# A change to a kernel

A Trainium2 kernel in raw Bass. Each change is traced through the code before it is run; then its result is given, and at the end why.

## The inputs

The reference program's inputs, by name, type and shape:

~~~text
x: float32 [8, 64, 256, 4]
x_txt: int32 [8, 77]
L0_tok_Wq_w: float32 [64, 64]
L0_tok_Wq_b: float32 [64]
L0_tok_Wk_w: float32 [64, 64]
L0_tok_Wk_b: float32 [64]
L0_tok_Wv_w: float32 [64, 64]
L0_tok_Wv_b: float32 [64]
L0_tok_w_bias: float32 [256, 256]
L0_tok_out_w: float32 [256, 256]
L0_tok_out_b: float32 [256]
L0_tok_ln_g: float32 [256]
L0_tok_ln_b: float32 [256]
L0_tok_local_mask: bool [256, 256]
L0_txt_emb_table: float32 [50257, 64]
L0_txt_conv_w: float32 [3, 64, 64]
L0_txt_conv_b: float32 [64]
L0_txt_spos0: float32 [64, 64]
L0_txt_spos1: float32 [64, 64]
L0_attn_q_proj_weight: float32 [256, 256]
L0_attn_k_proj_weight: float32 [256, 256]
L0_attn_v_proj_weight: float32 [256, 256]
L0_attn_o_proj_weight: float32 [256, 256]
L0_ffn_w_gate: int32 [768, 256]
L0_ffn_w_up: int32 [768, 256]
L0_ffn_w_down: int32 [256, 768]
~~~

## The kernel

This version passes the check below. Parts that the changes do not touch are left out, as marked.

~~~python
from contextlib import ExitStack
import numpy as np
import concourse.bass as bass
from concourse import mybir
B, F, L, H4, D = 8, 64, 256, 4, 64
MODEL = H4 * F
T = 77
S = L + T
HEADS, HD = 16, 16
HIDDEN = 768
P = 128
TILES = [(0, P), (P, P), (2 * P, T)]
KEND = [P, 2 * P, S]
QW = [S, S - P, T]
QOFF = [0, S, 2 * S - P]
PW = sum(QW)
CH = MODEL // P
HC = HIDDEN // P
SB = -(-S // 32)
EPS = 1e-5
PARTS_Q = [0, 1, 2, 0, 1, 0]
PARTS_K = [0, 0, 0, 1, 1, 2]
STK = HD * len(PARTS_Q)
# ... lines 24 to 40 stand in the diff
    i32, u8 = mybir.dt.int32, mybir.dt.uint8
    ALU, ACT, AX = mybir.AluOpType, mybir.ActivationFunctionType, mybir.AxisListType
    ctx = ExitStack()
    with ctx:
        def sb(name, shape, dt=f32):
            return ctx.enter_context(nc.sbuf_tensor(name, shape, dt))
        def sem(name):
            return ctx.enter_context(nc.semaphore(name))
        resid = sb("resid", [P, B, 3, MODEL])
        ident = sb("ident", [P, P])
        identb = sb("identb", [P, P], bf16)
# ... lines 52 to 95 left out
        hn = early(2, MODEL)
        hg = early(2, MODEL)
# ... lines 98 to 101 left out
        mask_sb = sb("mask_sb", [P, 2, L], u8)
        wqkv_sb = sb("wqkv_sb", [P, 3, CH, MODEL])
        wo_sb = sb("wo_sb", [P, 2, MODEL])
        st_a = sb("st_a", [P, 3, 6])
# ... lines 106 to 111 stand in the diff
        rest = sb("rest", [P, 4, S])
        qstack = [sb(f"qstack{p}", [P, HEADS * S], bf16) for p in range(2)]
        kstack = [sb(f"kstack{p}", [P, HEADS * S], bf16) for p in range(2)]
# ... lines 115 to 122 stand in the diff
        scale = sb("scale", [P, SB * 32])
        oh = sb("oh", [P, 4, S])
        OT = sb("OT", [P, 2, S])
        row_mask = sb("row_mask", [P, 2])
        st_f = sb("st_f", [P, 3, 6])
# ... lines 128 to 133 stand in the diff
        tg = late(S)
        ag = late(S)
        hh = late(2, S)
        hTh = late(HC, S, dt=f16)
        hTl = late(HC, S, dt=f16)
        ost = late(3, MODEL)
        wgu_sb = sb("wgu_sb", [P, 2, CH, HIDDEN], f16)
        wd_sb = sb("wd_sb", [P, HC, MODEL], f16)
        stage = probs[:, :, :, :].rearrange("p a b c -> p (a b c)")
        stage_gu = stage[:, 0:2 * CH * HIDDEN].bitcast(i32).rearrange("p (a c n) -> p a c n", a=2, c=CH)
        stage_d = stage[:, 2 * CH * HIDDEN:2 * CH * HIDDEN + HC * MODEL].bitcast(i32) \
            .rearrange("p (c n) -> p c n", c=HC)
# ... lines 146 to 154 stand in the diff
        mixout_mm mix_avg mix_norm mix_rstd att_rstd ffn_rstd hg_ready resid_ready packed
# ... lines 156 to 163 stand in the diff
            return not isinstance(n, int) or n >= k
        def before(n, k):
            return not isinstance(n, int) or n < k
        @block.sync
        def _(sp):
            def load(dst, src, name):
                sp.dma_start(dst, src).then_inc(s[name], 16)
            def load_x(n):
                load(xs[:, :, :], x_mix[bass.ds(n, 1)].rearrange("a p h l -> (a p) h l"), "x_loaded")
# ... lines 173 to 195 left out
            with sp.Fori(1, B) as n:
                sp.wait_ge(s["q_mm"], n)
                load_x(n)
                sp.wait_ge(s["xfb_ready"], n)
                load_xf(n)
            def store_parts(n, par):
                sp.wait_ge(s["part3"], 4 * n + 4)
                sp.wait_ge(s["part2"], 4 * n + 4)
                for qk in range(2):
                    for part in range(3):
                        sp.dma_start(qk_dram[par][qk, part].rearrange("(c p) t -> p c t", p=P),
                                     parts[:, part, 2 * qk:2 * qk + 2, :]).then_inc(s["parts_stored"], 16)
            def load_stacks(n, par, reused=True):
                sp.wait_ge(s["parts_stored"], 96 * (n + 1))
                sp.sem_inc(s["held_sync"], 1)
                if reused:
                    sp.wait_ge(s["st_mm"], 16 * (n - 1))
                for qk, (dst, order) in enumerate([(QS[par], PARTS_Q), (KS[par], PARTS_K)]):
                    for r, part in enumerate(order):
# ... lines 215 to 226 stand in the diff
                for dst, src in ((out[bass.ds(n, 1), 0:L, :].rearrange("a (t p) m -> p (a t) m", p=P),
                                  ost[:, 0:2, :]),
# ... lines 229 to 239 stand in the diff
            load_stacks(0, 0, False)
            step(0, 0)
            step(1, 1)
            with sp.Fori(1, PAIRS) as i:
                step(2 * i, 0)
                step(2 * i + 1, 1)
            step(B - 2, 0)
            step(LAST, 1)
# ... lines 248 to 254 stand in the diff
            g.memset(ident[:, :], 0.0).then_inc(s["consts_ready"], 1)
            g.memset(identb[:, :], 0.0).then_inc(s["consts_ready"], 1)
# ... lines 257 to 259 left out
            for m in (ident, identb):
# ... lines 261 to 271 left out
            for p in range(2):
                pool.wait_ge(s["stack_ones"], 2 + p)
                g.memset(KS[p][STK:P, :, :], 1.0).then_inc(s["stack_ones"], 1)
# ... lines 275 to 286 left out
            def inverse_root(n, counted, count, dst, src, done):
                pool.wait_ge(s[counted], count)
                g.tensor_tensor(dst[:, :], src[:, :], nhalf[:, 0:src.shape[1]], ALU.pow).then_inc(s[done], 1)
            def gain(n):
                inverse_root(n, "mix_norm", MIX_NORM * n + 6, rs_m, ve_m, "mix_rstd")
                pool.wait_ge(s["mix_norm"], MIX_NORM * (n + 1))
                g.tensor_tensor(hg[:, :, :], hn[:, :, :], gain_row, ALU.mult).then_inc(s["hg_ready"], 1)
# ... lines 294 to 301 stand in the diff
                    .then_inc(s["part3"], 1)
            def keep_past(n, k):
                for kt, (_, rows) in enumerate(TILES):
                    pool.wait_ge(s["exp_done"], 24 * n + 3 * k + kt + 1)
                    pool.sem_inc(s["held_pool"], 1)
# ... lines 307 to 316 left out
            def low_half(n, c):
                pool.wait_ge(s["h_hi"], HC * n + c + 1)
# ... lines 319 to 325 stand in the diff
                gain(n - 1)
            att_inverse_root(0)
# ... lines 328 to 330 left out
            gain(B - 2)
# ... lines 332 to 340 stand in the diff
                    pool.wait_ge(s["parts_stored"], 96 * (n + 1))
                    for c in range(4):
                        third_part(n + 1, c)
                for item in POOL_ORDER:
# ... lines 345 to 350 stand in the diff
                        low_half(n - 1, k)
# ... lines 352 to 358 left out
            for c in range(HC):
                low_half(LAST, c)
        @block.scalar
        def _(act):
# ... lines 363 to 370 left out
            def mixer_exps(n):
# ... lines 372 to 382 left out
                a.activation(tq[:, :, :], PB[0].rearrange("p (c l) -> p c l", c=CH), ACT.Tanh, scale=0.5,
                             bias=bqh[:, 0:1]).then_inc(s["tq_ready"], 1)
# ... lines 385 to 390 left out
            def xt_copy(n):
                act.wait_ge(s["xt_tr"], n + 1)
# ... lines 393 to 396 left out
            def first_parts(n, c):
                act.wait_ge(s["qk_mm"], 4 * n + c + 1)
                if since(n, 1) and c == 0:
                    act.wait_ge(s["parts_stored"], 96 * n)
                a.copy(parts[:, 0, c, :], PB[c % 2][:, 0:S]).then_inc(s["part1"], 1)
            def second_parts(n, c):
                act.wait_ge(s["rest_ready"], 4 * n + c + 1)
                a.copy(parts[:, 1, c, :], rest[:, c, :]).then_inc(s["part2"], 1)
            def v_copy(n, par, t):
                r = TILES[t][1]
                act.wait_ge(s["v_mm"], 3 * n + t + 1)
                if since(n, 2) and t == 0:
                    act.wait_ge(s["pv_mm"], 4 * (n - 1))
                for b in range(2):
                    a.copy(V[par].rearrange("p t (c b j) w -> p t c b j w", b=2, j=4)
# ... lines 412 to 426 stand in the diff
                for kt, (_, rows) in enumerate(TILES):
                    act.wait_ge(s["st_mm"], 16 * n + 2 * k + (1 if kt == 0 else 2))
                    off = 0 if kt < 2 else QW[1]
                    src = half[min(kt, 1)][0:rows, :].rearrange("p (h w) -> p h w", h=2)[:, :, off:off + QW[kt]]
                    a.activation(probs[0:rows, k % 4, :, QOFF[kt]:QOFF[kt] + QW[kt]], src, ACT.Exp,
                                 scale=HD ** -0.5).then_inc(s["exp_done"], 1)
# ... lines 433 to 446 stand in the diff
                    act.wait_ge(s["down_mm"], 3 * n)
# ... lines 448 to 460 stand in the diff
                    kind, k = item[0], int(item[1])
                    if kind == "e":
# ... lines 463 to 470 stand in the diff
            act.wait_ge(s["ffw_cast"], 2)
            step(0, 0)
            step(1, 1)
            with act.Fori(1, PAIRS) as i:
                step(2 * i, 0)
# ... lines 476 to 485 stand in the diff
            v.memset(resid[:, :, 2, :], 0.0).then_inc(s["text_dve"], 1)
# ... lines 487 to 489 left out
            v.tensor_tensor(wbm[:, :, :], wb_sb[:, :, :], mask_sb[:, :, :], ALU.mult).then_inc(s["mix_consts"], 1)
            xe = resid[0:T, :, 2, 0:F]
            x1 = resid[0:T, :, 2, 2 * F:3 * F]
            def text_embed():
# ... lines 494 to 496 left out
                v.scalar_tensor_tensor(out=xe, in0=emb_sb[:, :, :], scalar=float(F) ** 0.5,
                                       in1=pos_sb[:, :].unsqueeze(1).to_broadcast([T, B, F]),
                                       op0=ALU.mult, op1=ALU.add).then_inc(s["text_dve"], 1)
# ... lines 500 to 505 left out
            def text_softmax_in():
                dve.wait_ge(s["text_mm"], 1)
                v.tensor_copy(x1, PB[1][0:T, :].rearrange("p (n f) -> p n f", n=B)).then_inc(s["text_dve"], 1)
# ... lines 509 to 512 left out
                for k, src in enumerate((xe, x1)):
                    v.tensor_tensor(selx[:, k, :, :], src, smx[:, k, :].unsqueeze(2).to_broadcast([T, B, F]),
                                    ALU.subtract).then_inc(s["text_dve"], 1)
# ... lines 516 to 570 left out
            def mix_norm(n):
# ... lines 572 to 579 left out
                dve.sem_inc(s["held_dve"], 1)
# ... lines 581 to 587 left out
                for t in range(2):
                    v.tensor_scalar(hn[:, t, :], hpre[:, t, :], mv_m[:, t, 0:1], rs_m[:, t:t + 1],
                                    ALU.subtract, ALU.mult).then_inc(s["mix_norm"], 1)
            dve.wait_ge(s["loaded_mixw"], 96)
            v.tensor_scalar(bvh[:, :], bv_sb[:, :], 0.5, None, ALU.mult).then_inc(s["mix_consts"], 1)
            v.memset(mx[:, :, :], 0.0).then_inc(s["mix_consts"], 1)
            v.memset(MB[:, S:32 * SB], 1.0).then_inc(s["mix_consts"], 1)
# ... lines 595 to 612 left out
            text_softmax_out()
            mix_step(2, cast_ffn_weights, text_selectors)
            with dve.Fori(3, B - 1) as n:
                mix_step(n)
            def norm_stats(n, name, stats, mv, ve):
                base = LN_STEPS * n
                for t in range(3):
                    v.bn_stats(stats[:, t, :], resid[:, bass.ds(n, 1), t, :].rearrange("p a m -> p (a m)")) \
                        .then_inc(s[name], 1)
                dve.wait_ge(s[name], base + 3)
                dve.sem_inc(s["held_dve"], 1)
                for t in range(3):
# ... lines 625 to 643 stand in the diff
                    dve.wait_ge(s["part3"], 4 * n + c - 3)
                v.tensor_tensor(rest[:, c, :], PB[c % 2][:, 0:S], parts[:, 0, c, :], ALU.subtract) \
                    .then_inc(s["rest_ready"], 1)
            def row_max(n, u):
                t, h0, nh, per = SM[u]
                rows = TILES[t][1]
# ... lines 650 to 662 stand in the diff
                dve.wait_ge(s["oproj_mm"], 3 * n + (2 if t < 2 else 3))
                src = (MB[:, 0:MODEL], MB[:, MODEL:2 * MODEL], OB[:, 0:MODEL])[t]
                r = resid[0:rows, bass.ds(n, 1), t, :].rearrange("p a m -> p (a m)")
                v.tensor_tensor(r, r, src[0:rows, :], ALU.add).then_inc(s["attn_added"], 1)
            def normalise(n, g):
                ob = (OB, MB)[g % 2]
# ... lines 669 to 674 left out
                v.transpose(scale[:, :], denr[:, :].unsqueeze(2).to_broadcast([P, SB, 32])) \
                    .then_inc(s["norm_steps"], 1)
                dve.wait_ge(s["norm_steps"], 12 * n + 3 * g + 3)
                if since(n, 1):
# ... lines 679 to 754 stand in the diff
            mix_average(LAST)
            mix_norm(B - 2)
# ... lines 757 to 762 stand in the diff
            with dve.Fori(2, B - 2) as n:
                step(n)
            step(B - 2)
            step(LAST)
# ... lines 767 to 780 stand in the diff
            def text_transpose():
                pe.wait_ge(s["consts_ready"], 7)
                pe.wait_ge(s["text_dve"], 4)
                for n in range(B):
                    last = tr((PB[1], MB)[n // 4][0:F, T * (n % 4):T * (n % 4) + T], resid[0:T, n, 2, 0:F], ident[0:T, 0:T])
                last.then_inc(s["text_tr"], 1)
            def text_convolve():
                pe.wait_ge(s["loaded_text"], 64)
                pe.wait_ge(s["text_dve"], 6)
                for n in range(B):
                    for tap in range(3):
                        last = mm(PB[1][0:T, n * F:(n + 1) * F], xcT[:, n, tap:tap + T], conv_sb[:, tap, :],
                                  start=(tap == 0), stop=(tap == 2))
                last.then_inc(s["text_mm"], 1)
            def text_transpose_selectors():
                pe.wait_ge(s["text_dve"], 14)
                for k, b in enumerate((PB[1], MB)):
                    for m in range(B // 2):
                        last = tr(b[:, T * m:T * m + T], selx[:, k, 2 * m:2 * m + 2, :].rearrange("p n f -> p (n f)"),
                                  ident[0:T, 0:T])
                    last.then_inc(s["text_tr"], 1)
            def text_soft_positions():
                pe.wait_ge(s["text_dve"], 16)
                for odd, bank_ in enumerate((PB[1], MB)):
# ... lines 805 to 810 left out
                    last.then_inc(s["text_mm"], 1)
# ... lines 812 to 836 left out
            def mix_project(n):
# ... lines 838 to 840 left out
                for t in range(2):
                    for c in range(CH):
                        last = mm(OB[:, MODEL * t:MODEL * t + MODEL], yT[:, c, P * t:P * t + P], outw_sb[:, c, :],
                                  start=(c == 0), stop=(c == CH - 1))
                last.then_inc(s["mixout_mm"], 1)
# ... lines 846 to 863 left out
            def transpose_tokens(src, name):
                for t, (t0, rows) in enumerate(TILES):
                    for c in range(CH):
# ... lines 867 to 873 stand in the diff
                    pe.wait_ge(s["v_copied"], 6 * n)
                transpose_tokens(xln, "xt_tr")
            def query_key(n, c):
                if c < 2:
                    pe.wait_ge(s["xt_copied"], n + 1)
                else:
                    pe.wait_ge(s["rest_ready"], 4 * n + c - 1)
                for kc in range(CH):
                    last = mm(PB[c % 2][:, 0:S], wqkv_sb[:, c // 2, kc, P * (c % 2):P * (c % 2) + P], xlnT[:, kc, :],
                              start=(kc == 0), stop=(kc == CH - 1))
                last.then_inc(s["qk_mm"], 1)
            def values(n, t):
                if t < 2:
                    pe.wait_ge(s["rest_ready"], 4 * n + 3 + t)
                else:
                    pe.wait_ge(s["v_copied"], 6 * n + 2)
                t0, rows = TILES[t]
                for kc in range(CH):
                    last = mm(PB[t % 2][0:rows, 0:MODEL], xlnT[:, kc, t0:t0 + rows], wqkv_sb[:, 2, kc, :],
                              start=(kc == 0), stop=(kc == CH - 1))
                last.then_inc(s["v_mm"], 1)
            def scores_for_max(n, par, u):
                t, h0, nh, per = SM[u]
                t0, rows = TILES[t]
                if u >= 2:
                    pe.wait_ge(s["row_max"], len(SM) * n + u - 1)
                elif since(n, 1):
                    pe.wait_ge(s["exp_done"], 24 * n - (2 if u == 0 else 0))
                for i in range(nh):
                    h = h0 + i
                    o = 512 * (i // per) + KEND[t] * (i % per)
                    mm(half[u % 2][0:rows, o:o + KEND[t]], QS[par][0:STK, h, t0:t0 + rows], KS[par][0:STK, h, 0:KEND[t]],
                       start=True, stop=False)
# ... lines 907 to 921 stand in the diff
                    if kt < 2:
                        if k == 0:
                            pe.wait_ge(s["row_max"], len(SM) * n + 13 + kt)
# ... lines 925 to 927 left out
                    for i in range(2):
                        o = 512 * i + off
                        last = mm(half[min(kt, 1)][0:rows, o:o + QW[kt]], KS[par][0:STK + 2, 2 * k + i, t0:t0 + rows],
                                  QS[par][0:STK + 2, 2 * k + i, t0:S], start=True, stop=True)
                    if kt != 1:
                        last.then_inc(s["st_mm"], 1)
            def weighted_values(n, par, g):
                pe.wait_ge(s["selected"], 24 * n + 6 * (g + 1))
# ... lines 936 to 942 stand in the diff
                        last = mm((OB, MB)[g % 2][32 * j:32 * j + 32, t0:S], V[par][0:rows, kt, h, :],
                                  probs[0:rows, (h // 2) % 4, h % 2, QOFF[kt]:QOFF[kt] + QW[kt]],
                                  start=(kt == 0), stop=(kt == 2))
                last.then_inc(s["pv_mm"], 1)
            def out_project(n, t):
                t0, rows = TILES[t]
                pe.wait_ge(s["normed"], 4 * n + 4)
                pe.wait_ge(s["packed"], 2 * n + 2)
                dst = (MB[:, 0:MODEL], MB[:, MODEL:2 * MODEL], OB[:, 0:MODEL])[t]
                for c in range(2):
# ... lines 953 to 988 stand in the diff
                for u in range(len(SM)):
                    scores_for_max(n, par, u)
                    if since(n, 1):
                        if u == 1:
                            out_project(n - 1, 0)
                            out_project(n - 1, 1)
# ... lines 995 to 1023 stand in the diff
            pe.wait_ge(s["text_dve"], 18)
            pe.wait_ge(s["tq_ready"], B)
            att_transpose(0)
            query_key(0, 0)
            query_key(0, 1)
            mix_project(B - 2)
            query_key(0, 2)
            query_key(0, 3)
# ... lines 1032 to 1043 left out
            for t in range(3):
                out_project(LAST, t)
# ... lines 1046 to 1055 stand in the diff
    from concourse.bass_utils import run_bass_kernel_spmd
    x = {k: np.asarray(v) for k, v in inputs.items()}
# ... lines 1058 to 1103 left out
~~~

## The check

Each version is built for the chip and then run in the instruction-level simulator with its race detector on. The run must end, and the outputs must be finite and agree with the reference within bounds. A version can fail by a data race, a semaphore race, a deadlock, NaN or inf, wrong values, a read of memory that it has not written, or a refusal by the build. The simulator fills memory that was never written with NaN and refuses most reads of bytes that still belong to an earlier tile. The race detector takes semaphore waits and drains, with what follows from them, as order. Queue order serves between TensorE's matmuls and transposes, except in the row-tile case below; on another engine it does not order a compute instruction's write after an earlier compute instruction's read, whatever the distance. It also counts as data races, when nothing orders them, two engines on one PSUM bank and 32-partition quadrant, reads included; two matmuls from different row tiles of one tiling mode into one bank and quadrant; and two Pool instructions in which different Q7 cores both read or both write the same 16 partitions, the cores being counted from each operand's start partition. A wait on an engine's compute instruction covers its earlier compute instructions. Most reads of SBUF or PSUM bytes last written under another tensor's name are refused, padding included.

## Change 1, to the kernel above

~~~diff
--- before.py
+++ after.py
@@ -24,17 +24,21 @@
 MASKED = -1e30
 LAST = B - 1
 PAIRS = B // 2 - 1
-REST_AFTER = [6, 7, 9, 11]
-PE_ORDER = "s0 s1 g0 s2 w0 g1 s3 g2 s4 w1 s5 g3 s6 w2 g4 s7 g5 w3".split()
-ACT_ORDER = "e0 e1 t0 e2 h0 t1 e3 h1 t2 e4 h2 e5 t3 e6 h3 t4 e7 h4 t5 h5".split()
-DVE_ORDER = "h0 n0 h1 h2 n1 h3 n2 h4 h5 n3".split()
-POOL_ORDER = "s0 s1 s2 h0 s3 h1 s4 h2 s5 s6 h3 p0 s7 h4 h5 p1".split()
+REST_AFTER = [5, 6, 8, 9]
+QK_AFTER = [3, 4, 6, 8]
+DOWN_AFTER = [8, 9, 10]
+PE_ORDER = "s0 s1 g0 u0 s2 w0 g1 u1 s3 g2 s4 u2 w1 g3 s5 u3 s6 g4 w2 u4 s7 g5 u5 w3".split()
+ACT_ORDER = "e0 e1 t0 e2 h0 t1 e3 h1 t2 e4 h2 t3 e5 h3 e6 t4 h4 e7 t5 h5".split()
+DVE_ORDER = "a0 h0 n0 h1 h2 n1 h3 h4 n2 h5 n3".split()
+POOL_ORDER = "s0 s1 a0 s2 h0 s3 h1 s4 h2 s5 h3 s6 p0 h4 s7 h5 p1".split()
 HSCALE = 2.0 ** -4
 ARENA = 13700
 MIX_AVG, MIX_NORM = 4, 8
-LN_STEPS = 10
-SM = [(0, 8 * u, 8, 4) for u in range(2)] + [(1, 4 * u, 4, 2) for u in range(4)] + \
-     [(2, 2 * u, 2, 1) for u in range(8)]
+LN_STEPS = 7
+HH = HEADS // 2
+SM = [unit for h in (0, HH)
+      for unit in [(0, h, HH, 4), (1, h, 4, 2), (1, h + 4, 4, 2)] + [(2, h + 2 * i, 2, 1) for i in range(4)]]
+SMH = len(SM) // 2
 def build(nc, x_mix, x_flat, tokens, pos, wkv, wq, bq, ebk_in, bv_in, wbt, maskt, outw, rows3,
           emb, convw, spos, wqkv_t, wo_t, rmask, wgu, wd, out):
     f32, bf16, f16 = mybir.dt.float32, mybir.dt.bfloat16, mybir.dt.float16
@@ -106,6 +110,7 @@
         mv_a = sb("mv_a", [P, 3, 2])
         ve_a = sb("ve_a", [P, 3])
         rs_a = sb("rs_a", [P, 3])
+        nb_a = sb("nb_a", [P, 3])
         xln = sb("xln", [P, 3, MODEL])
         xlnT = sb("xlnT", [P, CH, S])
         parts = sb("parts", [P, 3, 4, S], bf16)
@@ -115,8 +120,8 @@
         QS, KS = ([x[:, :].rearrange("p (h t) -> p h t", h=HEADS) for x in xs2] for xs2 in (qstack, kstack))
         V = [sb(f"V{p}", [P, 3, HEADS, 32])[:, :, :, :] for p in range(2)]
         mx = sb("mx", [P, 3, HEADS])
-        mhl = sb("mhl", [P, 3, 2, HEADS], bf16)
-        mT = sb("mT", [2 * HEADS, S], bf16)
+        mhl = sb("mhl", [P, 3, 2, 2, HH], bf16)
+        mT = [sb(f"mT{p}", [2 * HH, S], bf16) for p in range(2)]
         probs = sb("probs", [P, 4, 2, PW])
         denT = sb("denT", [P, SB * 32])
         denr = sb("denr", [P, SB])
@@ -128,6 +133,7 @@
         mv_f = sb("mv_f", [P, 3, 2])
         ve_f = sb("ve_f", [P, 3])
         rs_f = sb("rs_f", [P, 3])
+        nb_f = sb("nb_f", [P, 3])
         xlnf = late(3, MODEL)
         xfh = late(CH, S, dt=f16)
         xfl = late(CH, S, dt=f16)
@@ -146,9 +152,11 @@
         bank = [ctx.enter_context(nc.psum_tensor(f"bank{i}", [P, 1024], f32)) for i in range(4)]
         half = [bank[0], bank[1]]
         PB = [bank[2][:, 0:512], bank[2][:, 512:1024]]
+        TAIL = [(PB[0], PB[1]), (bank[0][:, 0:512], bank[0][:, 512:1024])]
         OB, MB = bank[3][:, 0:512], bank[3][:, 512:1024]
+        TAIL_DOWN = [x[:, 0:MODEL] for x in (MB, OB, bank[1])]
         qk_dram = [nc.dram_tensor(f"qk_parts{p}", [2, 3, MODEL, S], bf16).ap() for p in range(2)]
-        m_dram = [nc.dram_tensor(f"max_rows{p}", [2 * HEADS, S], bf16).ap() for p in range(2)]
+        m_dram = [nc.dram_tensor(f"max_rows{p}", [2 * HH, S], bf16).ap() for p in range(2)]
         names = """loaded_tok loaded_text loaded_mixw loaded_wb loaded_rows loaded_attw loaded_ffw consts_ready gathered
         text_dve text_tr text_act text_mm ffw_cast mix_consts ew_ready
         x_loaded xf_loaded xfb_ready kv_mm q_mm ek_ready tq_ready ekv_ready sg_ready nd_mm
@@ -156,8 +164,8 @@
         att_ln xt_tr xt_copied qk_mm part1 rest_ready part2 part3 v_mm v_copied stack_ones
         parts_stored stacked0 stacked1 row_max_mm row_max maxima_ready mt_tr mt_copied m_stored m_loaded
         st_mm exp_done selected pv_mm norm_steps normed oproj_mm attn_added
-        ffn_ln fxt_tr fx_hi fx_lo gu_mm tanh_done a_ready h_ready h_hi h_lo down_mm final_ready
-        out_stored held_pool held_dve held_sync""".split()
+        ffn_ln att_applied ffn_applied fxt_tr fx_hi fx_lo gate_mm up_mm tanh_done a_ready h_ready h_hi h_lo down_mm final_ready
+        out_stored held_pool held_dve held_sync held_act""".split()
         s = {n: sem(n) for n in names}
         block = ctx.enter_context(nc.Block())
         def since(n, k):
@@ -215,12 +223,12 @@
                         sp.dma_start(dst[HD * r:HD * r + HD, :, :],
                                      qk_dram[par][qk, part].rearrange("(h i) t -> i h t", i=HD)) \
                             .then_inc(s[f"stacked{par}"], 16)
-            def max_rows(n, par):
-                sp.wait_ge(s["mt_copied"], n + 1)
-                sp.dma_start(m_dram[par], mT[:, :]).then_inc(s["m_stored"], 16)
-                sp.wait_ge(s["m_stored"], 16 * (n + 1))
-                sp.dma_start(QS[par][STK:STK + 2, :, :], m_dram[par].rearrange("(r h) t -> r h t", r=2)) \
-                    .then_inc(s["m_loaded"], 16)
+            def max_rows(n, par, hf):
+                sp.wait_ge(s["mt_copied"], 2 * n + hf + 1)
+                sp.dma_start(m_dram[hf], mT[hf][:, :]).then_inc(s["m_stored"], 16)
+                sp.wait_ge(s["m_stored"], 16 * (2 * n + hf + 1))
+                sp.dma_start(QS[par][STK:STK + 2, HH * hf:HH * hf + HH, :],
+                             m_dram[hf].rearrange("(r h) t -> r h t", r=2)).then_inc(s["m_loaded"], 16)
             def store_out(n):
                 sp.wait_ge(s["final_ready"], 3 * n + 3)
                 sp.sem_inc(s["held_sync"], 1)
@@ -229,11 +237,12 @@
                                  (out[bass.ds(n, 1), L:S, :].rearrange("a p m -> (a p) m"), ost[0:T, 2, :])):
                     sp.dma_start(dst, src).then_inc(s["out_stored"], 16)
             def step(n, par):
+                max_rows(n, par, 0)
                 if before(n, LAST):
                     store_parts(n + 1, 1 - par)
                 if since(n, 2):
                     store_out(n - 2)
-                max_rows(n, par)
+                max_rows(n, par, 1)
                 if before(n, LAST):
                     load_stacks(n + 1, 1 - par, since(n, 1))
             store_parts(0, 0)
@@ -248,7 +257,7 @@
             store_out(B - 2)
             store_out(B - 1)
             sp.wait_ge(s["out_stored"], 32 * B)
-            sp.wait_ge(s["m_loaded"], 16 * B)
+            sp.wait_ge(s["m_loaded"], 32 * B)
         @block.gpsimd
         def _(pool):
             g = nc.gpsimd
@@ -294,8 +303,13 @@
                 pool.wait_ge(s["hg_ready"], n + 1)
                 g.tensor_tensor(resid[:, bass.ds(n, 1), 0:2, :].rearrange("p a t m -> p (a t) m"), hg[:, :, :],
                                 shift_row, ALU.add).then_inc(s["resid_ready"], 1)
+            def norm_scales(n, ln, mv, ve, rs, nb, rstd):
+                inverse_root(n, ln, LN_STEPS * (n + 1), rs, ve, rstd)
+                pool.wait_ge(s[rstd], 2 * n + 1)
+                g.scalar_tensor_tensor(out=nb[:, :], in0=mv[:, :, 0], scalar=-1.0, in1=rs[:, :],
+                                       op0=ALU.mult, op1=ALU.mult).then_inc(s[rstd], 1)
             def att_inverse_root(n):
-                inverse_root(n, "att_ln", LN_STEPS * n + 7, rs_a, ve_a, "att_rstd")
+                norm_scales(n, "att_ln", mv_a, ve_a, rs_a, nb_a, "att_rstd")
             def third_part(n, c):
                 pool.wait_ge(s["part2"], 4 * n + c + 1)
                 g.tensor_tensor(parts[:, 2, c, :], rest[:, c, :], parts[:, 1, c, :], ALU.subtract) \
@@ -319,7 +333,7 @@
                 g.tensor_tensor(hTl[:, c, :], hh[:, c % 2, :], hTh[:, c, :], ALU.subtract) \
                     .then_inc(s["h_lo"], 1)
             def ffn_inverse_root(n):
-                inverse_root(n, "ffn_ln", LN_STEPS * n + 7, rs_f, ve_f, "ffn_rstd")
+                norm_scales(n, "ffn_ln", mv_f, ve_f, rs_f, nb_f, "ffn_rstd")
             residual_in(0)
             with pool.Fori(1, B - 1) as n:
                 residual_in(n)
@@ -332,9 +346,8 @@
             third_part(0, 2)
             third_part(0, 3)
             gain(LAST)
+            att_inverse_root(1)
             def step(n):
-                if before(n, LAST):
-                    att_inverse_root(n + 1)
                 if since(n, 1):
                     ffn_inverse_root(n - 1)
                 if before(n, LAST):
@@ -345,6 +358,9 @@
                     kind, k = item[0], int(item[1])
                     if kind == "s":
                         keep_past(n, k)
+                    elif kind == "a":
+                        if before(n, LAST - 1):
+                            att_inverse_root(n + 2)
                     elif kind == "p":
                         pack(n, k)
                     elif since(n, 1):
@@ -412,15 +428,28 @@
                            [0:r, t, :, b, :, HD * b:HD * b + HD],
                            PB[t % 2][0:r, 0:MODEL].rearrange("p (c b j w) -> p c b j w", c=2, b=2, j=4)[:, :, b]) \
                         .then_inc(s["v_copied"], 1)
-            def chunks(n):
-                for c in range(4):
-                    first_parts(n, c)
-                    second_parts(n, c)
-            def mt_copy(n):
-                act.wait_ge(s["mt_tr"], n + 1)
-                if since(n, 1):
-                    act.wait_ge(s["m_stored"], 16 * n)
-                a.copy(mT[:, :], OB[0:2 * HEADS, :].bitcast(bf16)[:, 0:S]).then_inc(s["mt_copied"], 1)
+            def chunk(n, c):
+                first_parts(n, c)
+                second_parts(n, c)
+            def mt_copy(n, hf):
+                act.wait_ge(s["mt_tr"], 2 * n + hf + 1)
+                if since(n, 1):
+                    act.wait_ge(s["m_stored"], 16 * (2 * n + hf - 1))
+                a.copy(mT[hf][:, :], OB[0:2 * HH, :].bitcast(bf16)[:, 0:S]).then_inc(s["mt_copied"], 1)
+            def norm_apply(n, rs, nb, rstd, applied, dst):
+                act.wait_ge(s[rstd], 2 * n + 2)
+                act.sem_inc(s["held_act"], 1)
+                for t in range(3):
+                    a.activation(dst[:, t, :], resid[:, bass.ds(n, 1), t, :].rearrange("p a m -> p (a m)"),
+                                 ACT.Identity, bias=nb[:, t:t + 1], scale=rs[:, t:t + 1]).then_inc(s[applied], 1)
+            def att_apply(n):
+                if since(n, 1):
+                    act.wait_ge(s["xt_tr"], n)
+                norm_apply(n, rs_a, nb_a, "att_rstd", "att_applied", xln)
+            def ffn_apply(n):
+                if since(n, 1):
+                    act.wait_ge(s["fxt_tr"], n)
+                norm_apply(n, rs_f, nb_f, "ffn_rstd", "ffn_applied", xlnf)
             def exps(n, k):
                 if since(n, 1) or k >= 4:
                     act.wait_ge(s["pv_mm"], 4 * n + k // 2 - 1)
@@ -433,14 +462,14 @@
             def fx_high(n):
                 act.wait_ge(s["fxt_tr"], n + 1)
                 if since(n, 1):
-                    act.wait_ge(s["gu_mm"], HC * n)
+                    act.wait_ge(s["up_mm"], HC * n)
                 a.copy(xfh[:, :, :], bank[2][:, :].rearrange("p (c w) -> p c w", c=2)[:, :, 0:S]) \
                     .then_inc(s["fx_hi"], 1)
-            def gate_tanh(n, c):
-                act.wait_ge(s["gu_mm"], HC * n + c + 1)
+            def gate_tanh(n, c, src=PB[0]):
+                act.wait_ge(s["gate_mm"], HC * n + c + 1)
                 if since(n, 1) or c >= 1:
                     act.wait_ge(s["a_ready"], HC * n + c)
-                a.activation(tg[:, :], PB[0][:, 0:S], ACT.Tanh, scale=0.5 / 127.0).then_inc(s["tanh_done"], 1)
+                a.activation(tg[:, :], src[:, 0:S], ACT.Tanh, scale=0.5 / 127.0).then_inc(s["tanh_done"], 1)
             def h_high(n, c):
                 act.wait_ge(s["h_ready"], HC * n + c + 1)
                 if since(n, 1) and c == 0:
@@ -448,13 +477,20 @@
                 a.copy(hTh[:, c, :], hh[:, c % 2, :]).then_inc(s["h_hi"], 1)
             def step(n, par):
                 if before(n, LAST):
+                    att_apply(n + 1)
                     xt_copy(n + 1)
-                    chunks(n + 1)
-                    v_copy(n + 1, 1 - par, 0)
-                mt_copy(n)
+                    chunk(n + 1, 0)
+                if since(n, 1):
+                    ffn_apply(n - 1)
                 if before(n, LAST):
-                    v_copy(n + 1, 1 - par, 1)
-                    v_copy(n + 1, 1 - par, 2)
+                    chunk(n + 1, 1)
+                mt_copy(n, 0)
+                if before(n, LAST):
+                    chunk(n + 1, 2)
+                    chunk(n + 1, 3)
+                    for t in range(3):
+                        v_copy(n + 1, 1 - par, t)
+                mt_copy(n, 1)
                 if since(n, 1):
                     fx_high(n - 1)
                 for item in ACT_ORDER:
@@ -463,8 +499,10 @@
                         exps(n, k)
                     elif since(n, 1):
                         (gate_tanh if kind == "t" else h_high)(n - 1, k)
+            att_apply(0)
             xt_copy(0)
-            chunks(0)
+            for c in range(4):
+                chunk(0, c)
             act.wait_ge(s["stack_ones"], 8)
             for t in range(3):
                 v_copy(0, 0, t)
@@ -476,10 +514,11 @@
                 step(2 * i + 1, 1)
             step(B - 2, 0)
             step(LAST, 1)
+            ffn_apply(LAST)
             fx_high(LAST)
-            for item in ACT_ORDER:
-                if item[0] != "e":
-                    (gate_tanh if item[0] == "t" else h_high)(LAST, int(item[1]))
+            for c in range(HC):
+                gate_tanh(LAST, c, TAIL[c % 2][0])
+                h_high(LAST, c)
         @block.vector
         def _(dve):
             v = nc.vector
@@ -625,19 +664,13 @@
                     v.bn_aggr(mv[:, t, :], stats[:, t, :]).then_inc(s[name], 1)
                 dve.wait_ge(s[name], base + 6)
                 v.tensor_scalar(ve[:, :], mv[:, :, 1], EPS, None, ALU.add).then_inc(s[name], 1)
-            def norm_apply(n, name, mv, rs, rstd, dst):
-                dve.wait_ge(s[rstd], n + 1)
-                for t in range(3):
-                    v.tensor_scalar(dst[:, t, :], resid[:, bass.ds(n, 1), t, :].rearrange("p a m -> p (a m)"),
-                                    mv[:, t, 0:1], rs[:, t:t + 1], ALU.subtract, ALU.mult).then_inc(s[name], 1)
             def att_stats(n):
                 dve.wait_ge(s["resid_ready"], n + 1)
                 dve.sem_inc(s["held_dve"], 1)
+                if since(n, 1):
+                    dve.wait_ge(s["att_applied"], 3 * n)
+                dve.sem_inc(s["held_dve"], 1)
                 norm_stats(n, "att_ln", st_a, mv_a, ve_a)
-            def att_apply(n):
-                if since(n, 1):
-                    dve.wait_ge(s["xt_tr"], n)
-                norm_apply(n, "att_ln", mv_a, rs_a, "att_rstd", xln)
             def take_rest(n, c):
                 dve.wait_ge(s["part1"], 4 * n + c + 1)
                 if since(n, 1):
@@ -650,13 +683,14 @@
                 dve.wait_ge(s["row_max_mm"], len(SM) * n + u + 1)
                 src = half[u % 2][0:rows, :].rearrange("p (h w) -> p h w", h=nh)[:, :, 0:KEND[t]]
                 v.tensor_reduce(mx[0:rows, t, h0:h0 + nh], src, axis=AX.X, op=ALU.max).then_inc(s["row_max"], 1)
-            def split_max(n):
-                dve.wait_ge(s["row_max"], len(SM) * (n + 1))
-                if since(n, 1):
-                    dve.wait_ge(s["mt_tr"], n)
-                v.tensor_scalar(mhl[:, :, 0, :], mx[:, :, :], -1.0, None, ALU.mult).then_inc(s["maxima_ready"], 1)
-                dve.wait_ge(s["maxima_ready"], 2 * n + 1)
-                v.scalar_tensor_tensor(out=mhl[:, :, 1, :], in0=mx[:, :, :], scalar=-1.0, in1=mhl[:, :, 0, :],
+            def split_max(n, hf):
+                dve.wait_ge(s["row_max"], len(SM) * n + SMH * (hf + 1))
+                if since(n, 1):
+                    dve.wait_ge(s["mt_tr"], 2 * n + hf - 1)
+                m = mx[:, :, HH * hf:HH * hf + HH]
+                v.tensor_scalar(mhl[:, :, hf, 0, :], m, -1.0, None, ALU.mult).then_inc(s["maxima_ready"], 1)
+                dve.wait_ge(s["maxima_ready"], 4 * n + 2 * hf + 1)
+                v.scalar_tensor_tensor(out=mhl[:, :, hf, 1, :], in0=m, scalar=-1.0, in1=mhl[:, :, hf, 0, :],
                                        op0=ALU.mult, op1=ALU.subtract).then_inc(s["maxima_ready"], 1)
             def add_attention(n, t):
                 rows = TILES[t][1]
@@ -679,76 +713,73 @@
                     dve.wait_ge(s["packed"], 2 * (n - 1) + g // 2 + 1)
                 v.scalar_tensor_tensor(out=oh[:, g, :], in0=scale[:, 0:S], scalar=row_mask[:, g % 2:g % 2 + 1],
                                        in1=ob[:, 0:S], op0=ALU.mult, op1=ALU.mult).then_inc(s["normed"], 1)
-            def ffn_apply(n):
-                if since(n, 1):
-                    dve.wait_ge(s["fxt_tr"], n)
-                norm_apply(n, "ffn_ln", mv_f, rs_f, "ffn_rstd", xlnf)
             def ffn_stats(n):
                 dve.wait_ge(s["attn_added"], 3 * n + 3)
+                dve.sem_inc(s["held_dve"], 1)
+                if since(n, 1):
+                    dve.wait_ge(s["ffn_applied"], 3 * n)
                 dve.sem_inc(s["held_dve"], 1)
                 norm_stats(n, "ffn_ln", st_f, mv_f, ve_f)
             def fx_low(n):
                 dve.wait_ge(s["fx_hi"], n + 1)
                 if since(n, 1):
-                    dve.wait_ge(s["gu_mm"], HC * n)
+                    dve.wait_ge(s["up_mm"], HC * n)
                 v.tensor_tensor(xfl[:, :, :], bank[2][:, :].rearrange("p (c w) -> p c w", c=2)[:, :, 0:S],
                                 xfh[:, :, :], ALU.subtract).then_inc(s["fx_lo"], 1)
-            def hidden(n, c):
+            def hidden(n, c, banks=PB):
                 dve.wait_ge(s["tanh_done"], HC * n + c + 1)
-                v.scalar_tensor_tensor(out=ag[:, :], in0=tg[:, :], scalar=1.0, in1=PB[0][:, 0:S],
+                v.scalar_tensor_tensor(out=ag[:, :], in0=tg[:, :], scalar=1.0, in1=banks[0][:, 0:S],
                                        op0=ALU.add, op1=ALU.mult).then_inc(s["a_ready"], 1)
                 dve.wait_ge(s["a_ready"], HC * n + c + 1)
+                dve.wait_ge(s["up_mm"], HC * n + c + 1)
                 if since(n, 1) or c >= 2:
                     dve.wait_ge(s["h_lo"], HC * n + c - 1)
                 v.scalar_tensor_tensor(out=hh[:, c % 2, :], in0=ag[:, :], scalar=HSCALE / (2 * 127.0 ** 2),
-                                       in1=PB[1][:, 0:S], op0=ALU.mult, op1=ALU.mult).then_inc(s["h_ready"], 1)
-            def finish(n, t):
+                                       in1=banks[1][:, 0:S], op0=ALU.mult, op1=ALU.mult).then_inc(s["h_ready"], 1)
+            def finish(n, t, banks=None):
                 if since(n, 1) and t == 0:
                     dve.wait_ge(s["out_stored"], 32 * n)
                 rows = TILES[t][1]
                 dve.wait_ge(s["down_mm"], 3 * n + (2 if t < 2 else 3))
-                src = (OB[:, 0:MODEL], OB[:, MODEL:2 * MODEL], MB[:, 0:MODEL])[t]
+                src = (banks or (MB[:, 0:MODEL], MB[:, MODEL:2 * MODEL], OB[:, 0:MODEL]))[t]
                 v.scalar_tensor_tensor(out=ost[0:rows, t, :], in0=src[0:rows, :], scalar=1.0 / (127.0 * HSCALE),
                                        in1=resid[0:rows, bass.ds(n, 1), t, :].rearrange("p a m -> p (a m)"),
                                        op0=ALU.mult, op1=ALU.add).then_inc(s["final_ready"], 1)
             def step(n):
                 for u in range(len(SM)):
                     row_max(n, u)
-                    if before(n, LAST):
-                        if u == 0:
-                            att_stats(n + 1)
-                        if u == 1:
-                            att_apply(n + 1)
-                        if u in REST_AFTER:
-                            take_rest(n + 1, REST_AFTER.index(u))
+                    if u == SMH - 1:
+                        split_max(n, 0)
+                    if before(n, LAST) and u in REST_AFTER:
+                        take_rest(n + 1, REST_AFTER.index(u))
                     if since(n, 1):
                         if u == 2:
                             add_attention(n - 1, 0)
                             add_attention(n - 1, 1)
-                        if u == 4:
+                        if u == 3:
                             add_attention(n - 1, 2)
                             ffn_stats(n - 1)
-                        if u == 5:
-                            ffn_apply(n - 1)
                     if since(n, 2):
-                        if u == 10:
+                        if u == 11:
                             finish(n - 2, 0)
                             finish(n - 2, 1)
                         if u == 12:
                             finish(n - 2, 2)
-                split_max(n)
+                split_max(n, 1)
                 if since(n, 1):
                     fx_low(n - 1)
                 for item in DVE_ORDER:
                     kind, k = item[0], int(item[1])
                     if kind == "n":
                         normalise(n, k)
+                    elif kind == "a":
+                        if before(n, LAST - 1):
+                            att_stats(n + 2)
                     elif since(n, 1):
                         hidden(n - 1, k)
             text_positions()
             dve.wait_ge(s["text_dve"], 18)
             att_stats(0)
-            att_apply(0)
             mix_divide(LAST)
             take_rest(0, 0)
             take_rest(0, 1)
@@ -757,6 +788,7 @@
             take_rest(0, 2)
             take_rest(0, 3)
             mix_norm(LAST)
+            att_stats(1)
             dve.wait_ge(s["loaded_attw"], 48)
             step(0)
             step(1)
@@ -767,14 +799,13 @@
             for t in range(3):
                 add_attention(LAST, t)
             ffn_stats(LAST)
-            ffn_apply(LAST)
             for t in range(3):
                 finish(B - 2, t)
             fx_low(LAST)
             for c in range(HC):
-                hidden(LAST, c)
+                hidden(LAST, c, TAIL[c % 2])
             for t in range(3):
-                finish(LAST, t)
+                finish(LAST, t, TAIL_DOWN)
         @block.tensor
         def _(pe):
             mm, tr = nc.tensor.matmul, nc.tensor.transpose
@@ -867,7 +898,7 @@
                         last = tr(PB[c][:, t0:t0 + rows], src[0:rows, t, P * c:P * c + P], ident[0:rows, 0:rows])
                 last.then_inc(s[name], 1)
             def att_transpose(n):
-                pe.wait_ge(s["att_ln"], LN_STEPS * (n + 1))
+                pe.wait_ge(s["att_applied"], 3 * (n + 1))
                 if since(n, 3):
                     pe.wait_ge(s["h_ready"], HC * (n - 2))
                 if since(n, 1):
@@ -907,15 +938,17 @@
                     last = mm(half[u % 2][0:rows, o + t0:o + t0 + rows], identb[:, 0:rows], causal[:, 0:rows],
                               start=False, stop=True)
                 last.then_inc(s["row_max_mm"], 1)
-            def transpose_max(n):
-                pe.wait_ge(s["maxima_ready"], 2 * n + 2)
-                if since(n, 1):
+            def transpose_max(n, hf):
+                pe.wait_ge(s["maxima_ready"], 4 * n + 2 * hf + 2)
+                if hf == 0 and since(n, 1):
                     pe.wait_ge(s["attn_added"], 3 * n)
-                if since(n, 2):
+                if hf == 1 and since(n, 2):
                     pe.wait_ge(s["final_ready"], 3 * (n - 1))
+                elif hf == 1:
+                    pe.wait_ge(s["mt_copied"], 2 * n + 1)
                 for t, (t0, rows) in enumerate(TILES):
-                    last = tr(OB[0:2 * HEADS, :].bitcast(bf16)[:, t0:t0 + rows],
-                              mhl[0:rows, t, :, :].rearrange("p a h -> p (a h)"), identb[0:rows, 0:rows])
+                    last = tr(OB[0:2 * HH, :].bitcast(bf16)[:, t0:t0 + rows],
+                              mhl[0:rows, t, hf, :, :].rearrange("p a h -> p (a h)"), identb[0:rows, 0:rows])
                 last.then_inc(s["mt_tr"], 1)
             def scores_transposed(n, par, k):
                 for kt, (t0, rows) in enumerate(TILES):
@@ -936,7 +969,7 @@
                 if g >= 2:
                     pe.wait_ge(s["normed"], 4 * n + g - 1)
                 elif g == 0:
-                    pe.wait_ge(s["mt_copied"], n + 1)
+                    pe.wait_ge(s["mt_copied"], 2 * n + 2)
                 for kt, (t0, rows) in enumerate(TILES):
                     for j in range(4):
                         h = 4 * g + j
@@ -953,36 +986,44 @@
                     last = mm(dst[0:rows, :], OT[:, c, t0:t0 + rows], wo_sb[:, c, :], start=(c == 0), stop=(c == 1))
                 last.then_inc(s["oproj_mm"], 1)
             def ffn_transpose(n):
-                pe.wait_ge(s["ffn_ln"], LN_STEPS * (n + 1))
+                pe.wait_ge(s["ffn_applied"], 3 * (n + 1))
                 if not before(n, LAST):
                     pe.wait_ge(s["h_ready"], HC * n)
                 else:
                     pe.wait_ge(s["v_copied"], 6 * B if isinstance(n, int) and n == B - 2 else 6 * (n + 3))
                 transpose_tokens(xlnf, "fxt_tr")
-            def gate_up(n, c):
+            def ffn_product(n, c, gu, dst):
+                for kc in range(CH):
+                    for x in (xfh, xfl):
+                        last = mm(dst[:, 0:S], wgu_sb[:, gu, kc, P * c:P * c + P], x[:, kc, :],
+                                  start=(kc == 0 and x is xfh), stop=(kc == CH - 1 and x is xfl))
+                last.then_inc(s[("gate_mm", "up_mm")[gu]], 1)
+            def gate(n, c):
                 if c == 0:
                     pe.wait_ge(s["fx_lo"], n + 1)
                 else:
+                    pe.wait_ge(s["a_ready"], HC * n + c)
+                ffn_product(n, c, 0, PB[0])
+            def up(n, c):
+                if c:
                     pe.wait_ge(s["h_ready"], HC * n + c)
-                for gu in range(2):
-                    for kc in range(CH):
-                        for x in (xfh, xfl):
-                            last = mm(PB[gu][:, 0:S], wgu_sb[:, gu, kc, P * c:P * c + P],
-                                      x[:, kc, :], start=(kc == 0 and x is xfh), stop=(kc == CH - 1 and x is xfl))
-                last.then_inc(s["gu_mm"], 1)
+                ffn_product(n, c, 1, PB[1])
+            def down_products(dst, t, c):
+                t0, rows = TILES[t]
+                for x in (hTh, hTl):
+                    last = mm(dst[0:rows, :], x[:, c, t0:t0 + rows], wd_sb[:, c, :],
+                              start=(c == 0 and x is hTh), stop=(c == HC - 1 and x is hTl))
+                return last
             def down(n, t):
                 if t == 0:
                     pe.wait_ge(s["h_hi"], HC * (n + 1))
                     pe.wait_ge(s["h_lo"], HC * (n + 1))
-                    pe.wait_ge(s["attn_added"], 3 * B if not before(n, LAST) else 3 * (n + 2))
-                    if not before(n, LAST):
-                        pe.wait_ge(s["final_ready"], 3 * n)
-                t0, rows = TILES[t]
-                dst = (OB[:, 0:MODEL], OB[:, MODEL:2 * MODEL], MB[:, 0:MODEL])[t]
+                    pe.wait_ge(s["attn_added"], 3 * (n + 2))
+                if t == 2 and before(n, B - 2):
+                    pe.wait_ge(s["mt_copied"], 2 * (n + 2) + 1)
+                dst = (MB[:, 0:MODEL], MB[:, MODEL:2 * MODEL], OB[:, 0:MODEL])[t]
                 for c in range(HC):
-                    for x in (hTh, hTl):
-                        last = mm(dst[0:rows, :], x[:, c, t0:t0 + rows], wd_sb[:, c, :],
-                                  start=(c == 0 and x is hTh), stop=(c == HC - 1 and x is hTl))
+                    last = down_products(dst, t, c)
                 last.then_inc(s["down_mm"], 1)
             def step(n, par, turns):
                 pe.wait_ge(s[f"stacked{par}"], 192 * turns)
@@ -995,29 +1036,31 @@
                         if u == 3:
                             out_project(n - 1, 2)
                     if before(n, LAST):
-                        if u == 4:
+                        if u == 2:
                             att_transpose(n + 1)
-                        if u in (5, 6, 8, 10):
-                            query_key(n + 1, (5, 6, 8, 10).index(u))
-                    if since(n, 2) and u in (7, 9, 11):
-                        down(n - 2, (u - 7) // 2)
+                        if u in QK_AFTER:
+                            query_key(n + 1, QK_AFTER.index(u))
+                    if u == SMH + 1:
+                        transpose_max(n, 0)
+                    if since(n, 2) and u in DOWN_AFTER:
+                        down(n - 2, DOWN_AFTER.index(u))
+                    if before(n, LAST) and u in (11, 12):
+                        values(n + 1, u - 11)
                 if before(n, LAST):
-                    values(n + 1, 0)
-                transpose_max(n)
-                if before(n, LAST):
-                    values(n + 1, 1)
                     values(n + 1, 2)
+                transpose_max(n, 1)
                 if since(n, 1):
                     ffn_transpose(n - 1)
-                pe.wait_ge(s["m_loaded"], 16 * (n + 1))
                 for item in PE_ORDER:
                     kind, k = item[0], int(item[1])
                     if kind == "s":
+                        if k in (0, 4):
+                            pe.wait_ge(s["m_loaded"], 32 * n + 16 * (k // 4 + 1))
                         scores_transposed(n, par, k)
                     elif kind == "w":
                         weighted_values(n, par, k)
                     elif since(n, 1):
-                        gate_up(n - 1, k)
+                        (gate if kind == "g" else up)(n - 1, k)
             text_soft_positions()
             averages(LAST)
             pe.wait_ge(s["loaded_attw"], 48)
@@ -1046,10 +1089,25 @@
             for t in range(3):
                 down(B - 2, t)
             ffn_transpose(LAST)
-            for c in range(HC):
-                gate_up(LAST, c)
-            for t in range(3):
-                down(LAST, t)
+            for c in range(HC + 1):
+                if c < HC:
+                    if c == 0:
+                        pe.wait_ge(s["fx_lo"], B)
+                    elif c >= 2:
+                        pe.wait_ge(s["a_ready"], HC * LAST + c - 1)
+                    ffn_product(LAST, c, 0, TAIL[c % 2][0])
+                    if c >= 2:
+                        pe.wait_ge(s["h_ready"], HC * LAST + c - 1)
+                    ffn_product(LAST, c, 1, TAIL[c % 2][1])
+                if c == 1:
+                    pe.wait_ge(s["final_ready"], 3 * LAST)
+                if c:
+                    pe.wait_ge(s["h_hi"], HC * LAST + c)
+                    pe.wait_ge(s["h_lo"], HC * LAST + c)
+                    for t in range(3):
+                        last = down_products(TAIL_DOWN[t], t, c - 1)
+                        if c == HC:
+                            last.then_inc(s["down_mm"], 1)
 def kernel(**inputs):
     import concourse.bacc as bacc
     from concourse import mybir as mb
~~~

### Trace

1. Hunks in order.
- Constants: order strings, LN_STEPS 10 to 7, and SM split into two head halves of 7 units (SMH=7).
- Buffers: nb_a, nb_f; mhl gains a half axis; mT becomes two [16,S] tiles; TAIL and TAIL_DOWN name banks; m_dram becomes [16,S] per half. Semaphores att_applied, ffn_applied, gate_mm, up_mm and held_act are added.
- SP: max_rows runs per half, twice a step. The final m_loaded wait is 32*B.
- Pool: norm_scales writes rs and nb. The att root moves two steps ahead.
- ACT: applies both norms, with mt_copy per half and a new interleaving.
- DVE: the applies leave, split_max runs per half, stats move, and finish reads MB, MB, OB.
- PE: transpose_max per half, gate and up separate, down into MB, MB, OB, m_loaded waited in two parts, new tail.

2. SM counts. Units 0 to 6 cover heads 0-7 (one, two and four units for tiles 0, 1, 2) and 7 to 13 cover heads 8-15. The length stays 14. `row_max` waits of 14n+u-1 still protect `half[u % 2]`. `split_max(n,0)` waits for 14n+7, so mx[:,:,0:8] is whole; hf=1 waits for 14n+14. For tile 2, rows of mx from 77 up come from the memset. The count is right.

3. LN_STEPS. norm_stats gives 3 bn_stats, 3 bn_aggr and 1 add, or 7. The root waits for 7(n+1). rstd takes two increments: Pool waits for 2n+1 before reading rs, and ACT for 2n+2. Can att_stats(n) overwrite mv or ve under a reader? It waits for att_applied 3n, which follows both Pool reads. The ffn side is alike with ffn_applied.

4. Is nb legal and correct? `mv[:, :, 0]` and rs are SBUF [128,3] fp32 operands on Pool, giving nb = -mean*rs. ACT Identity computes rs*x+nb, the same normalisation. The Trainium skill gives scale and bias as per-partition pointers. Whether Pool accepts this two-operation form the Trainium skill does not say.

5. Norm schedule. The prologue makes stats 0 and 1; step n makes stats n+2 for n below 6 on DVE, with the Pool item guarded alike. att_apply(n+1) in step n finds its rstd from step n-1. xln is protected by xt_tr, and xlnf by fxt_tr. Pool's calls of step are partly left out; no verdict rests on them.

6. Could the new interleaving deadlock? PE at u=6 waits for rest_ready 4(n+1)+1, which DVE gives after row_max 5; that needs chunk 0 from ACT, fed by query_key at u=3. At u=8 query_key(…,3) needs take_rest index 1 after row_max 6, and ACT chunk 1 follows ffn_apply(n-1), whose stats run at DVE u=3. transpose_max(n,0) then needs split_max(n,0), already past on DVE. DVE take_rest index 2 at u=8 needs ACT past mt_copy(n,0), which that transpose frees. DVE finish at u=11 needs down at PE u=9. No cycle appears.

7. OB and MB. transpose_max(n,0) waits for attn_added 3n, so the last projection is read. down t=2 at u=10 waits for mt_copied 2n+1. transpose_max(n,1) waits for final_ready 3(n-1), so finish(n-2,2) has read OB; for n below 2 it waits for mt_copied 2n+1. weighted_values 0 waits for mt_copied 2n+2. These close the bank questions.

8. mhl and mT reuse. maxima_ready is 4n+2hf+2 for each half. mhl waits for mt_tr 2n+hf-1, which is exactly the same half of step n-1. mT[hf] waits for m_stored 16(2n+hf-1), the same half's store. m_dram[hf] was last read by load (n-1,hf); PE waited for m_loaded 32n before going on to transpose (n,0), so that store is ordered behind the read.

9. m_stored. SP issues store (n,0), waits for 16(2n+1), then later store (n,1) and waits for 16(2n+2). At most one store is in flight, so each threshold has one meaning.

10. m_loaded. Load (n,0) is issued with `.then_inc(s["m_loaded"], 16)` and SP goes on to store_parts, store_out and `max_rows(n, par, 1)`. The latter waits for mt_copied 2n+2 and m_stored 16(2n+2), then issues load (n,1) on the same semaphore. Does either wait imply that load (n,0) landed? mt_copied 2n+2 comes from ACT after PE's transpose_max(n,1), which needs maxima_ready, final_ready or mt_copied. None depends on m_loaded of step n. parts_stored and out_stored do not either. The first PE wait on it lies after that, before s0: `32 * n + 16 * (k // 4 + 1)`.

11. With numbers, n=0: PE waits for 16 at k=0 and 32 at k=4. Both loads may be issued before the first wait passes. If load (0,1) can contribute all or part of the 16, the wait on `m_loaded` does not show which load met it, and scores_transposed(0,0,0) reads STK+2 rows, rows 96:98 of QS[0] for heads 0-7 among them. At n=3 the values are 112 and 128 with the same ambiguity; at n=7, 240 and 256. The Trainium skill's DMA page says completion is not FIFO per issuing engine, and that two DMAs in flight on one semaphore can fill each other's count. The former single load per step, waited at 16(n+1), had no second load beside it.

12. Does some other wait cover the data before k=0? Waits on PE there are v_copied, ffn_applied, row_max and the m_loaded wait itself; none follows the load. The ambiguity stays open.

13. FFN and tail. gate c waits for a_ready 6n+c, so PB0 is read; up c waits for h_ready 6n+c, so PB1 is read. In the tail, TAIL alternates PB and bank0, with a_ready and h_ready 42+c-1 from c=2. TAIL_DOWN occupies three distinct banks, so the interleaved groups keep their bits; final_ready 21 frees MB and OB. hidden waits for up_mm before PB1. Those close.

14. Forecast: banks, counters and queue order appear to hold. The open place is the partial wait on m_loaded, met by either of two unordered loads in every step. A detector of semaphore races should report it at step 0, ahead of any stale-row data race that follows from it.

Verdict before the run: it fails with a semaphore race (chance of passing: 22 in 100).

### Result

The version was refused by the build.

~~~text
ValueError: I-471: Engine Pool is invalid for TensorScalarPtr instruction. Must be DVE. A scalar_tensor_tensor runs only on the Vector engine (DVE), and the compiler refuses the program. Use nc.vector.scalar_tensor_tensor
  line 261, in build: @block.gpsimd
  line 341, in _: att_inverse_root(0)
  line 312, in att_inverse_root: norm_scales(n, "att_ln", mv_a, ve_a, rs_a, nb_a, "att_rstd")
  line 309, in norm_scales: g.scalar_tensor_tensor(out=nb[:, :], in0=mv[:, :, 0], scalar=-1.0, in1=rs[:, :],
~~~

## Trying a fix

The build stops at `g.scalar_tensor_tensor` in `norm_scales`, reached from `att_inverse_root(0)`: this instruction runs only on the Vector engine, and the change issues it on Pool. Trace step 4 left exactly that open. The ffn side shares the helper, and no other printed Pool line uses the form. A repair must give nb = -mean * rs by accepted operations. `norm_stats` on the Vector engine can write -mean into nb with `tensor_scalar`, and Pool can then multiply by rs with `tensor_tensor`, a form it already runs. That is a third kind of increment, so `LN_STEPS` becomes 8. The refusal also hides the fault of trace steps 10 and 11: both halves' loads raise `m_loaded`, and no wait on `m_loaded` orders the second behind the first. One wait in `max_rows` supplies that order while the maxima stay split into halves.

~~~diff
--- before.py
+++ after.py
@@ -35,5 +35,5 @@
 ARENA = 13700
 MIX_AVG, MIX_NORM = 4, 8
-LN_STEPS = 7
+LN_STEPS = 8
 HH = HEADS // 2
 SM = [unit for h in (0, HH)
@@ -228,4 +228,6 @@
                 sp.dma_start(m_dram[hf], mT[hf][:, :]).then_inc(s["m_stored"], 16)
                 sp.wait_ge(s["m_stored"], 16 * (2 * n + hf + 1))
+                if hf:
+                    sp.wait_ge(s["m_loaded"], 16 * (2 * n + 1))
                 sp.dma_start(QS[par][STK:STK + 2, HH * hf:HH * hf + HH, :],
                              m_dram[hf].rearrange("(r h) t -> r h t", r=2)).then_inc(s["m_loaded"], 16)
@@ -307,6 +309,5 @@
                 inverse_root(n, ln, LN_STEPS * (n + 1), rs, ve, rstd)
                 pool.wait_ge(s[rstd], 2 * n + 1)
-                g.scalar_tensor_tensor(out=nb[:, :], in0=mv[:, :, 0], scalar=-1.0, in1=rs[:, :],
-                                       op0=ALU.mult, op1=ALU.mult).then_inc(s[rstd], 1)
+                g.tensor_tensor(nb[:, :], nb[:, :], rs[:, :], ALU.mult).then_inc(s[rstd], 1)
             def att_inverse_root(n):
                 norm_scales(n, "att_ln", mv_a, ve_a, rs_a, nb_a, "att_rstd")
@@ -654,5 +655,5 @@
             with dve.Fori(3, B - 1) as n:
                 mix_step(n)
-            def norm_stats(n, name, stats, mv, ve):
+            def norm_stats(n, name, stats, mv, ve, nb):
                 base = LN_STEPS * n
                 for t in range(3):
@@ -665,4 +666,5 @@
                 dve.wait_ge(s[name], base + 6)
                 v.tensor_scalar(ve[:, :], mv[:, :, 1], EPS, None, ALU.add).then_inc(s[name], 1)
+                v.tensor_scalar(nb[:, :], mv[:, :, 0], -1.0, None, ALU.mult).then_inc(s[name], 1)
             def att_stats(n):
                 dve.wait_ge(s["resid_ready"], n + 1)
@@ -671,5 +673,5 @@
                     dve.wait_ge(s["att_applied"], 3 * n)
                 dve.sem_inc(s["held_dve"], 1)
-                norm_stats(n, "att_ln", st_a, mv_a, ve_a)
+                norm_stats(n, "att_ln", st_a, mv_a, ve_a, nb_a)
             def take_rest(n, c):
                 dve.wait_ge(s["part1"], 4 * n + c + 1)
@@ -720,5 +722,5 @@
                     dve.wait_ge(s["ffn_applied"], 3 * n)
                 dve.sem_inc(s["held_dve"], 1)
-                norm_stats(n, "ffn_ln", st_f, mv_f, ve_f)
+                norm_stats(n, "ffn_ln", st_f, mv_f, ve_f, nb_f)
             def fx_low(n):
                 dve.wait_ge(s["fx_hi"], n + 1)
~~~

Pool now multiplies by `tensor_tensor` only. It waits for 8(n+1), which covers nb, and the Vector engine rewrites nb only after `att_applied` or `ffn_applied` reaches 3n. The base+3 and base+6 waits keep their meaning. The new `m_loaded` wait of 16(2n+1) needs only a load already issued, so it cannot deadlock. The first load of a step follows the tensor engine's wait for 32n. What remains is a further hidden fault in the large reordering or in left-out lines. Chance of passing: 73 in 100.

The patched version passed the check.

The run confirms that the build accepts the patched lines and that they pass the check; the patched version was not run on a chip. The patch cures the refusal. The `m_loaded` wait was not tested alone, so no run shows that fault or its cure. One semaphore per half would serve as well. "a third kind of increment": it is the fourth, after `bn_stats`, `bn_aggr` and the `ve` add.

## Why change 1 failed

The rule comes from the message: this instruction form runs only on the Vector engine, whatever its operands, semaphores and counts. Before the change Pool's only part in these norms was to raise `ve` to a power by `tensor_tensor`, and the Vector engine used the mean directly in its own `tensor_scalar`. The refused build gives no program.

The trace in hindsight. Step 4 left the deciding question open. It checked shapes, dtype and the algebra of the new Pool instruction, but step 14 then dropped its legality from the ranking. The printed code gave a hint, not a proof: every other printed `scalar_tensor_tensor` is called through `v`, while the printed Pool arithmetic uses `g.tensor_tensor`. A build refusal also comes before any race, so this place should have been ranked first. The forecast of step 14 and the verdict named a semaphore race, but the version never reached the race detector. Step 5 is also inexact at n=0: there `att_apply(1)` takes its root from the prologue's `att_inverse_root(1)`, since no step comes before. The refusal does not depend on this.

Steps 10 to 12 named a second fault: a step's two loads share `m_loaded`, so the wait at k=0 can be met by either. As to the semaphore, the argument holds on the printed code. The second load's increment is not counted by that wait, and it is ordered neither after the wait nor after the first load's increments. The Trainium skill's page "DMA: Bandwidth & Descriptors" describes that hazard for two DMAs in flight on one semaphore, but no run shows it here. The patched version orders the second load behind the first with `sp.wait_ge(s["m_loaded"], 16 * (2 * n + 1))`, so the wait at k=0 has one meaning.

To carry over. When a change puts an instruction kind on an engine where the passing code never issues it, check the kind against that engine first, and keep an open legality question in the ranking above any race. Here `scalar_tensor_tensor` runs only on the Vector engine, while `tensor_tensor` is accepted on Pool.
